# A change to a kernel

A Trainium2 kernel in Tile. Each change is traced through the code before it is run; then its result is given, and at the end why.

## The kernel

This version passes the check below. Parts that the changes do not touch are left out, as marked.

~~~python
from contextlib import ExitStack
import concourse.bass as bass
import concourse.tile as tile
from concourse import mybir
from concourse._compat import with_exitstack
F32 = mybir.dt.float32
AF = mybir.ActivationFunctionType
ALU = mybir.AluOpType
PSUM = bass.MemoryType.PSUM
NL = 4
C = 64
K = 3
EPS = 1e-8
SCALE = 1.0 / float((C * K**2) ** 0.5)
BLUR2 = [x / 32.0 for x in (1.0, 6.0, 15.0, 20.0, 15.0, 6.0, 1.0)]
@with_exitstack
def kernel_body(
    ctx: ExitStack,
    tc: tile.TileContext,
    x: bass.AP,
    x_ends: bass.AP,
    params_s: bass.AP,
# ... lines 23 to 25 left out
):
    nc = tc.nc
    NP, P, NXC = x.shape
    B = 2 * NP
    NQ = B // 4
    HB = B // 2
    NT = 9
    T, Bo = slice(0, C), slice(C, P)
    HALF = (T, Bo)
    nc_v, nc_a, nc_g = nc.vector, nc.scalar, nc.gpsimd
    ctx.enter_context(tc.manual_schedule())
    const = ctx.enter_context(tc.tile_pool(name="const", bufs=1))
    setup = ctx.enter_context(tc.tile_pool(name="setup", bufs=2))
    wd_pool = ctx.enter_context(tc.tile_pool(name="wd_pool", bufs=4))
    s_pool = ctx.enter_context(tc.tile_pool(name="s_pool", bufs=4))
    r_pool = ctx.enter_context(tc.tile_pool(name="r_pool", bufs=2))
    wf_pool = ctx.enter_context(tc.tile_pool(name="wf_pool", bufs=3))
    tpool = ctx.enter_context(tc.tile_pool(name="tpool", bufs=2))
    mpool = ctx.enter_context(tc.tile_pool(name="mpool", bufs=1))
    gpool = ctx.enter_context(tc.tile_pool(name="gpool", bufs=1))
    opool = ctx.enter_context(tc.tile_pool(name="opool", bufs=2))
    ps_conv = ctx.enter_context(tc.tile_pool(name="ps_conv", bufs=2, space=PSUM))
    ps_w = ctx.enter_context(tc.tile_pool(name="ps_w", bufs=1, space=PSUM))
    ps_y = ctx.enter_context(tc.tile_pool(name="ps_y", bufs=1, space=PSUM))
    NM = 2 * C
    N1 = 16
    PS = NM + N1 + 2 * NL
    par_s = const.tile([P, PS + NM + B - N1], F32, name="par_s")
    KC = K * C
    par = const.tile([P, 8 * KC + C], F32, name="par")
# ... lines 56 to 66 left out
    def mwT(l):
        at = C * (l - 2) if l >= 2 else PS + C * l
        return par_s[:, at : at + C]
    def styT(bs):
        at = NM if bs.stop <= N1 else PS + NM - N1
        return par_s[:, at + bs.start : at + bs.stop]
    def weights(at):
        return par[:, at : at + KC].rearrange("i (k o) -> i k o", k=K)
# ... lines 75 to 77 left out
    NX = 2
    PL = NXC // 3
    Xs = [const.tile([P, 2, NXC], F32, name=f"X{i}") for i in range(NX)]
    def load(q, planes=slice(0, 3)):
        if q < NQ:
            at = slice(planes.start * PL, planes.stop * PL)
            for c in range(2):
                nc.sync.dma_start(Xs[q % NX][:, c, at], x[2 * q + c, :, at])
    one = const.tile([P, 1], F32, name="one")
    eps = const.tile([P, 1], F32, name="eps")
    Z = const.tile([P, 384], F32, name="Z")
    E = const.tile([P, NT, C], F32, name="E")
    w1s = const.tile([P, K + 1, K, C], F32, name="w1s")
# ... lines 91 to 96 left out
    Xe = const.tile([P, B, 8], F32, name="Xe")
    def unit(pool, name):
        if pool is ps_w:
            return [pool.tile([P, 512], F32, tag=f"u{r}", name=f"{name}_{r}") for r in range(2)]
        t = pool.tile([P, 2, 512], F32, tag="u", name=name)
        return [t[:, r, :] for r in range(2)]
    NB = 340
    Y = ps_y.tile([P, 2, 512], F32, name="Y")
    def zeros_to_y(sets, n, start=True):
        for i in range(sets):
            rows = HALF[i % 2]
            for cols in HALF:
                nc.tensor.matmul(
                    Y[cols, i % 2, :n],
                    Z[rows, :C],
                    Z[rows, :n],
                    start=start,
                    stop=True,
                    skip_group_check=not start,
                )
    sc, ssq, var, dm, nw = (
        const.tile([P, NL, B], F32, name=n) for n in ("sc", "ssq", "var", "dm", "nw")
    )
    wsq = const.tile([P, NL, K, C], F32, name="wsq")
    q2 = const.tile([P, NL, C], F32, name="q2")
    mbs = const.tile([P, NL], F32, name="mbs")
    def by_layer(ps, bs):
        n = bs.stop - bs.start
        return ps[:, : NL * n].rearrange("c (l b) -> c l b", l=NL)
    def mod_matmul(bs, ps, ls=range(NL)):
        for l in ls:
            for cols in HALF:
                nc.tensor.matmul(
                    by_layer(ps, bs)[cols, l], mwT(l), styT(bs), start=True, stop=True
                )
    def mod_scale(bs, src, ls):
        m = mbs[:, ls, None].to_broadcast([P, ls.stop - ls.start, bs.stop - bs.start])
        nc_v.scalar_tensor_tensor(
            sc[:, ls, bs], by_layer(src, bs)[:, ls], SCALE, m, op0=ALU.mult, op1=ALU.add
        )
    def mod_by_layer(bs, src, dst, f):
        for l in range(NL):
            nc_a.activation(
                dst[:, l, bs], by_layer(src, bs)[:, l], f, bias=mbs[:, l : l + 1], scale=SCALE
            )
    def mod_square(bs, ls=slice(0, NL)):
        nc_v.tensor_mul(ssq[:, ls, bs], sc[:, ls, bs], sc[:, ls, bs])
    def q2_sum(ls):
        nc_v.tensor_add(q2[T, ls], wsq[T, ls, 0, :], wsq[T, ls, 1, :])
        nc_v.tensor_add(q2[T, ls], q2[T, ls], wsq[T, ls, 2, :])
    def var_matmul(bs, ps, ls=range(NL), start=True):
        for l in ls:
            first = start if isinstance(start, bool) else l == start[0]
            for cols in HALF:
                nc.tensor.matmul(
                    by_layer(ps, bs)[cols, l],
                    q2[T, l, :],
                    ssq[T, l, bs],
                    start=first,
                    stop=True,
                    skip_group_check=not first,
                )
    def var_root(bs, src, ls=slice(0, NL), dst=None, eng=nc_a):
        src = by_layer(src, bs)[:, ls]
        dst = dm[:, ls, bs] if dst is None else dst
        nc_a.activation(dst, src, AF.Abs_reciprocal_sqrt, bias=eps)
        if eng is nc_a:
            nc_a.activation(var[:, ls, bs], src, AF.Identity, bias=eps)
        else:
            eng.tensor_scalar(var[:, ls, bs], src, EPS, None, op0=ALU.add)
    d2 = const.tile([P, 16], F32, name="d2")
    n2 = const.tile([P, 16], F32, name="n2")
    def newton(v, y, n):
        nc_v.tensor_mul(n, y, v)
        nc_v.scalar_tensor_tensor(n, n, -0.5, y, op0=ALU.mult, op1=ALU.mult)
        nc_v.scalar_tensor_tensor(y, n, 1.5, y, op0=ALU.add, op1=ALU.mult)
    def first_inverse(bs, src):
        var_root(bs, src, slice(2, 3), d2[:, None], nc_v)
        newton(var[:, 2, bs], d2, n2)
    def var_newton(bs, ls=slice(0, NL)):
        newton(var[:, ls, bs], dm[:, ls, bs], nw[:, ls, bs])
    ALT, ODD, DOWN = slice(0, 4, 2), slice(1, 4, 2), (slice(3, 4), slice(1, 2))
    tA, tB, tC, t0, t0b, t0c, t3, td, tb = (
        const.tile([P, NQ, 2], F32, name=n) for n in ("tA", "tB", "tC", "t0", "t0b", "t0c", "t3", "td", "tb")
# ... lines 181 to 194 left out
    def table_A(bs, d):
        table(nc_v, tA, bs, slice(0, 4, 3), slice(1, 3), sc[:, 3, bs], d)
    def table_B(bs):
        table(nc_g, tB, bs, ALT, DOWN, sc[:, 2, bs], sc[:, 1, bs])
    def table_0(bs):
        table(nc_g, t0, bs, ALT, ODD, sc[:, 0, bs], 1.0)
    def table_0_kinds():
        for t, f in ((t0b, 1.0 / 3.0), (t0c, -2.0)):
            nc_g.tensor_scalar_mul(t, t0, f)
    def table_C(bs, eng=nc_g):
        table(eng, tC, bs, slice(0, 2), slice(2, 4), dm[:, 1, bs], dm[:, 0, bs])
    def table_3(bs):
        table(nc_g, t3, bs, ALT, ODD, dm[:, 3, bs], var[:, 3, bs])
        table(nc_g, td, bs, slice(0, 2), slice(2, 4), dm[:, 3, bs], 1.0)
    def table_b(bs):
        table(nc_g, tb, bs, slice(0, 2), slice(2, 4), oc[:, bs], 1.0)
    def blur_scale(ks):
        for i in ks:
            nc_a.activation(w1s[:, i], w1r, AF.Copy, scale=BLUR2[i])
# ... lines 214 to 236 left out
    def blur_copy(ps, engs):
        for r, (i, j) in enumerate(((0, 5), (5, NT))):
            dst, src = E[:, i:j].rearrange("c e i -> c (e i)"), ps[r][:, : (j - i) * C]
            if engs[r] is nc_a:
                nc_a.copy(dst, src)
            else:
                engs[r].tensor_copy(dst, src)
# ... lines 244 to 246 left out
    def scaled_copy(eng, dst, src, f):
        if eng is nc_a:
            nc_a.activation(dst, src, AF.Copy, scale=f)
        else:
            eng.tensor_scalar(dst, src, f, None, op0=ALU.mult)
    w3x = const.tile([P, 5, C], F32, name="w3x")
    w2n = const.tile([P, 2, C], F32, name="w2n")
    En = const.tile([P, 4, C], F32, name="En")
    def split_weights():
        nc_g.tensor_copy(w3x[:, :K], w3)
        nc_g.tensor_add(w3x[:, K:], w3[:, : K - 1], w3[:, 1:])
        nc_g.tensor_add(w2n, woi[2][:, : K - 1], woi[2][:, 1:])
        nc_g.tensor_scalar_mul(w2n, w2n, -1.0)
    def negated_taps():
        nc_g.tensor_scalar_mul(En, E[:, 1:8:2], -1.0)
    DIRECT = 3
    def scale3(q, engs=(nc_a, nc_a)):
        wd = []
        src = w3 if q < DIRECT else w3x
        n = src.shape[1]
        for j in range(2):
            t = wd_pool.tile([P, 5, C], F32, tag="wd", name=f"wd{q}_{j}")
            scaled_copy(engs[j], t[:, :n], src, tA[:, q, j : j + 1])
            wd.append(t)
        chain[q] = wd
    def tap_matmul(ps, wd, at, n, weight, taps, first=False, last=False):
        for r, rows in enumerate(HALF):
            for c, cols in enumerate(HALF):
                nc.tensor.matmul(
                    ps[r][cols, at * C : (at + n) * C],
                    weight[rows],
                    wd[c if r == 0 else 1 - c][rows, taps],
                    start=first,
                    stop=last,
                    skip_group_check=True,
                )
    def s_tiles(q):
        t = s_pool.tile([P, 2, 8, C], F32, tag="S", name=f"S{q}")
        return [t[:, r] for r in range(2)], t
    def flat(t):
        return t.rearrange("c a o -> c (a o)")
    EVEN = slice(0, K, 2)
    plain = set()
    def stage1(q, pool=None, engs=(nc_a, nc_a), between=None):
        wd = chain[q]
        ps = unit(pool or ps_w, f"psS{q}")
        plain.add(q)
        for k in range(K):
# ... lines 295 to 302 left out
    def stage1_a(q, ps=None):
        ps = ps or unit(ps_w, f"psS{q}")
        wd = chain[q]
        tap_matmul(ps, wd, 3, 2, woi[2][:, 0, :], EVEN, first=True)
        tap_matmul(ps, wd, 4, 2, woi[2][:, 2, :], EVEN)
        tap_matmul(ps, wd, 2, 1, woi[2][:, 1, :], slice(1, 2))
        st, t = s_tiles(q)
        for r in range(2):
            src = ps[r][:, 2 * C : 6 * C].rearrange("c (a o) -> c a o", o=C)
            scaled_copy(nc_a, st[r][:, 0:7:2], src, tB[:, q, r : r + 1])
        chain[q] = wd, ps, st, t
    def stage1_b(q, eng=nc_v):
# ... lines 315 to 317 left out
        for r in range(2):
# ... lines 319 to 324 left out
            )
        if eng is not nc_v:
            eng.tensor_add(t[:, :, 4], t[:, :, 4], t[:, :, 0])
        chain[q] = st
        whole[q] = t
    SHARED = 5, 6
    pshare = const.tile([P, 2, 2, C], F32, name="pshare")
# ... lines 332 to 334 left out
    def tap_differences():
        d = Ed[:, :4].rearrange("c (a b) o -> c a b o", a=2)
        for b in range(2):
            nc_g.tensor_sub(d[:, :, b], E[:, 4 * b : 4 * b + 5 : 4], E[:, 2:7:4])
        nc_g.tensor_sub(Ed[:, 4:], En[:, 1:4:2], En[:, 2:3].to_broadcast([P, 2, C]))
    def share_sums(q):
        t = whole[q]
        nc_v.tensor_add(t[:, :, 1:8:6], t[:, :, 2:4], t[:, :, 4:6])
    def chain_matmul(dst, weight, st, slots, last=False):
        for r, rows in enumerate(HALF):
            for c, cols in enumerate(HALF):
                nc.tensor.matmul(
                    dst[r][cols],
                    weight[rows],
                    st[c if r == 0 else 1 - c][rows, slots, :],
                    start=False,
                    stop=last,
                    skip_group_check=True,
                )
    def share(q, ps):
        p12, p34 = (blocks(ps, slice(i, i + 1)) for i in SHARED)
        chain_matmul(p12, E[:, 2], chain[q], slice(1, 2))
        chain_matmul(p34, E[:, 6], chain[q], slice(1, 2))
        chain_matmul(p34, En[:, 2], chain[q], slice(7, 8))
    def share_out(q, ps):
        for r, src in enumerate(blocks(ps, slice(SHARED[0], SHARED[1] + 1))):
            nc_a.copy(pshare[:, r], src)
    def share_copy(q):
        ps = unit(ps_w, f"psR{q}")
        for r in range(2):
            nc_a.copy(
                ps[r][:, 2 * C : 6 * C].rearrange("c (a b o) -> c a b o", a=2, b=2),
                pshare[:, r, :, None, :].to_broadcast([P, 2, 2, C]),
            )
        shared_ps[q] = ps
# ... lines 370 to 392 left out
    def stage2(q, pool=None, engs=(nc_a, nc_a), between=None):
        st = chain[q]
        shared = q in shared_ps
        ps = stage2_rest(q) if shared else unit(pool or ps_w, f"psR{q}")
        for n, e in enumerate(() if shared else (-2, -1, 0, 1, 2, 3, 4, 5, 6)):
            if e % 2 == 0:
# ... lines 399 to 415 left out
        t = r_pool.tile([P, 2, 10, C], F32, tag="R", name=f"R{q}")
# ... lines 417 to 420 left out
    TAPS = slice(0, 9, 3), slice(1, 9, 3), slice(2, 9, 3)
    def tap(kind, g):
        return K * g + kind
    def new_w(q):
        Wq[q] = (
            wf_pool.tile([P, 9, 2, C], F32, tag="Wf", name=f"Wf{q}"),
            wf_pool.tile([P, 3, K, 2, C], F32, tag="H", name=f"H{q}"),
        )
    def tap_shares():
        nc_g.tensor_sub(Wd[:, 0], woi[0][:, 0, :], woi[0][:, 1, :])
        nc_g.tensor_sub(Wd[:, 1], woi[0][:, 2, :], woi[0][:, 1, :])
    def blocks(ps, at):
        return [b.rearrange("c (a o) -> c a o", o=C)[:, at, :] for b in ps]
    def same_row(dst, weight, t, slots, first=False, last=False):
        for r, rows in enumerate(HALF):
            for c, cols in enumerate(HALF):
                nc.tensor.matmul(
                    dst[r][cols],
                    weight[rows],
                    t[rows, c, slots, :],
                    start=first,
                    stop=last,
                    skip_group_check=True,
                )
    def w_by_group(q, r):
        return Wq[q][0][:, :, r].rearrange("c (g k) o -> c g k o", k=K)
    def stage3_out(q, ps, kinds, engs=(nc_a, nc_a)):
        for r in range(2):
            n = len(kinds)
            src = ps[r][:, : n * K * C].rearrange("c (g k o) -> c g k o", k=n, o=C)
            dst = w_by_group(q, r)[:, :, kinds[0] : kinds[0] + n]
            scaled_copy(engs[r], dst, src, t0[:, q, r : r + 1])
    def r_sums(q, eng):
        t = chain[q]
        for r in (slice(0, 2),) if eng is nc_v else PAIR:
            eng.tensor_add(t[:, r, 7:10], t[:, r, 0:6:2], t[:, r, 1:7:2])
    shared_w = {}
    def stage3_b(q, ps, ahead):
# ... lines 459 to 466 left out
        for i, (at, weight, slots) in enumerate(plan):
            if ahead and i == len(plan) - 1:
                share(ahead, ps)
            same_row(blocks(ps, at), weight, t, slots, i == 0, i == len(plan) - 1)
# ... lines 471 to 494 left out
    def stage3(q, part, pool=None, engs=(nc_a, nc_a)):
        t = chain[q]
        ps = unit(pool or ps_w, f"psW{q}_{part}")
        if part == 0:
            new_w(q)
# ... lines 500 to 519 left out
    def identity(q):
        for r in range(2):
            nc_a.activation(x3[:, r], idn3, AF.Copy, scale=t3[:, q, r : r + 1])
    def residual(q, made):
        W = Wq[q][0]
        if made:
            v = W[:, tap(1, 1)]
            nc_v.tensor_add(v, v, x3)
            return
        for r in range(2):
            v = W[:, tap(1, 1), r, :]
            nc_v.scalar_tensor_tensor(v, idn3, t3[:, q, r : r + 1], v, op0=ALU.mult, op1=ALU.add)
    def sum_of(out, x, f, y, op=ALU.add):
        nc_v.scalar_tensor_tensor(out, x, f, y, op0=ALU.mult, op1=op)
    def taps(q):
        W, H_ = Wq[q]
        merged = (*(W[:, i] for i in TAPS), *(H_[:, i] for i in range(3)))
        return [t.rearrange("c g r o -> c g (r o)") for t in merged]
    def combine_a(q, made=False):
        chain.pop(q)
        a, b, c, h1, h2, h3 = taps(q)
        sum_of(h1, c, -2.0, a)
        residual(q, made)
        sum_of(h3, h1, 1.0 / 6.0, b)
    def combine_b(q, steps=range(3)):
        a, b, c, h1, h2, h3 = taps(q)
        plan = (h2, c, -0.5, a), (h1, b, -3.0, h2, ALU.subtract), (h2, h2, -1.0 / 3.0, b)
        for i in steps:
            sum_of(*plan[i])
    NJ = NB + 2
    Ts = {}
    Gs = {}
    A = {}
    SLOT = {0: ("T04", 0), 4: ("T04", 1), 1: ("T12", 0), 2: ("T12", 1), 3: ("T3", 0)}
    BOTH_PAIRS = slice(0, 2)
    PAIR = slice(0, 1), slice(1, 2)
    def plane(buf, i, pairs=BOTH_PAIRS):
        at = PL * (2 - i) if i < 3 else PL * 2 + 1
        return buf[:, pairs, at : at + NJ]
    def t_tile(q, tag):
        if (q, tag) not in Ts:
            Ts[q, tag] = tpool.tile([P, 2, 1 + (tag != "T3"), PL], F32, tag=tag, name=f"{tag}_{q}")
        return Ts[q, tag]
    def g_tile(q):
        if q not in Gs:
            Gs[q] = gpool.tile([P, 2, 3 * PL], F32, tag="G", name=f"G{q}")
        return Xs[q % NX], Gs[q]
    def in3(q, pairs=BOTH_PAIRS):
        if q < NQ:
            X, t = Xs[q % NX], t_tile(q, "T3")
            nc_v.tensor_sub(t[:, pairs, 0, :NJ], plane(X, 3, pairs), plane(X, 1, pairs))
    def in_g01(q, pairs=BOTH_PAIRS):
        if q < NQ:
            X, g = g_tile(q)
            sum_of(g[:, pairs, PL:], X[:, pairs, : 2 * PL], 0.5, X[:, pairs, PL:], ALU.subtract)
    def in_g2(q, pairs=BOTH_PAIRS):
        if q < NQ:
            X, g = g_tile(q)
            sum_of(plane(g, 2, pairs), plane(X, 3, pairs), 0.5, plane(X, 2, pairs), ALU.subtract)
    def in1(q, eng):
        if q < NQ:
            t, g = t_tile(q, "T12"), Gs[q]
            eng.tensor_add(t[:, :, 0, :NJ], plane(g, 2), plane(g, 1))
    def in2(q, eng):
        if q < NQ:
            t, g = t_tile(q, "T12"), Gs[q]
            eng.tensor_sub(t[:, :, 1, :NJ], plane(g, 2), plane(g, 1))
    def in04(q, pairs=BOTH_PAIRS):
        if q < NQ:
            t, g = t_tile(q, "T04"), Gs[q]
            a, b = g[:, pairs, :NJ], g[:, pairs, 2 * PL : 2 * PL + NJ]
            both = lambda v, step: bass.AP(
                v.tensor, v.offset, [*(list(d) for d in v.ap[:-1]), [step, 2], [1, NJ]]
            )
            nc_v.tensor_sub(t[:, pairs, :, :NJ], both(a, PL), both(b, 1))
    def product(q, m, ps, groups=range(K)):
        W, H_ = Wq[q]
        tag, i = SLOT[m]
        for g in groups:
            for s, rows in enumerate(HALF):
                for c, cols in enumerate(HALF):
# ... lines 601 to 604 left out
                    nc.tensor.matmul(
                        ps[s][cols, :NB],
                        w,
                        Ts[q, tag][rows, c, i, g : g + NB],
                        start=(g == 0 and m == 3),
                        stop=(g == K - 1),
                        skip_group_check=True,
                    )
    def m_tile(tag, q, bufs=1):
        return mpool.tile([P, 2, NB], F32, tag=tag, name=f"{tag}_{q}", bufs=bufs)
    m3c, y1w = {}, {}
    def parts(q):
        if isinstance(A[q], list):
            return [(slice(s, s + 1), A[q][s][:, None, :NB]) for s in range(2)]
        return [(slice(0, 2), A[q][:, :, :NB])]
    def banks(q):
        return A[q] if isinstance(A[q], list) else [A[q][:, s] for s in range(2)]
    Y_banks = [Y[:, s] for s in range(2)]
    def open_a(q):
        A[q] = ps_conv.tile([P, 2, 512], F32, tag="u", name=f"psA{q}")
        return banks(q)
    def conv3(q, pool=None):
        if pool:
            A[q] = unit(pool, f"psA{q}")
        elif q not in A:
            open_a(q)
        product(q, 3, banks(q))
    def copy_m3(q):
        m3c[q] = m_tile("m3", q)
        for s, a in parts(q):
            nc_a.copy(m3c[q][:, s], a)
    def conv1(q, *groups):
        product(q, 1, banks(q), groups or range(K))
    def sum1(q):
        y1w[q] = m_tile("y1", q, 2)
        for s, a in parts(q):
            sum_of(y1w[q][:, s], a, 2.0, m3c[q][:, s])
    def conv2(q, *groups):
        product(q, 2, banks(q), groups or range(K))
    def sum2(q, steps=(0, 1), wide=True):
        if 0 in steps:
            m3 = m3c.pop(q)
            whole = parts(q) if wide else [(s, a[:, :NB]) for s, a in enumerate(banks(q))]
            for s, a in whole:
                sum_of(Y[:, s, :NB], m3[:, s], 3.0, a)
        for s, a in parts(q) if 1 in steps else ():
            nc_v.tensor_sub(y1w[q][:, s], y1w[q][:, s], a)
    def conv4(q, *groups):
        product(q, 4, Y_banks, groups or range(K))
    def conv0(q, *groups):
        product(q, 0, banks(q), groups)
    os = {}
    def output(q, i, s, eng=nc_a):
        if q not in os:
            os[q] = opool.tile([P, 2, K, NB], F32, tag="o", name=f"o{q}")
        d3, add = td[:, q, s : s + 1], tb[:, q, s : s + 1]
        src = (banks(q)[s][:, :NB], y1w[q][:, s], Y[:, s, :NB])[i]
        dst = os[q][:, s, i]
        if eng is nc_a:
            nc_a.activation(dst, src, AF.Identity, bias=add, scale=d3)
        else:
            eng.tensor_scalar(dst, src, d3, add, op0=ALU.mult, op1=ALU.add)
    def store(q, s, planes=slice(0, K), queue=nc.sync):
        queue.dma_start(
            out[q, :, s, planes.start * NB : planes.stop * NB],
            os[q][:, s, planes].rearrange("c i j -> c (i j)"),
        )
    raw = const.tile([P, 512], F32, name="raw")
    WIDE = 6
    ends_ps = {}
    def slot(matmuls, n, ps, wide=WIDE):
        matmuls(ps)
        ends_ps[0] = ps, max(n, wide)
    def last(i, n, j):
        ps, w = ends_ps[0]
        return ps[i][:, : n * w].rearrange("c (b j) -> c b j", b=n)[:, :, :j]
    a1, b1s, c0f, c2f, Da, oc = (
        const.tile([P, B], F32, name=n) for n in ("a1", "b1s", "c0f", "c2f", "Da", "oc")
    )
    wsum = const.tile([P, 3, C], F32, name="wsum")
    cc = [const.tile([P, B], F32, name=f"cc{l}") for l in range(2)]
    def weight_sums(*layers):
        for i in layers:
            w = (woi[1], wio[2], wio[3])[i]
            nc_g.tensor_add(wsum[:, i, :], w[:, 0, :], w[:, 1, :])
            nc_g.tensor_add(wsum[:, i, :], wsum[:, i, :], w[:, 2, :])
    w0s = [woi[0]] + [const.tile([P, K, C], F32, name=f"w0s{i}") for i in range(2)]
    idn3 = const.tile([P, C], F32, name="idn3")
    x3 = const.tile([P, 2, C], F32, name="x3")
    def scaled_weights():
        for t, f in zip(w0s[1:], (1.0 / 3.0, -2.0)):
            nc_g.tensor_scalar_mul(t, woi[0], f)
        nc_g.tensor_scalar_mul(idn3, idn, 1.0 / 3.0)
    def vector_a1(bs):
        nc_g.tensor_mul(a1[:, bs], sc[:, 2, bs], sc[:, 1, bs])
    def vector_Da(bs):
        nc_g.tensor_mul(Da[:, bs], sc[:, 3, bs], dm[:, 2, bs])
    def with_bias(dst, v, l, bs):
        n = bs.stop - bs.start
        nc_g.tensor_mul(dst[:, bs], v[:, bs], bb[:, l : l + 1].to_broadcast([P, n]))
    def vector_c0(bs):
        with_bias(c0f, dm[:, 1], 0, bs)
    def vector_b1(bs):
        with_bias(b1s, sc[:, 2], 1, bs)
    def vector_c2(bs):
        with_bias(c2f, sc[:, 3], 2, bs)
    def const_matmul(l, bs, ps):
        src = c0f if l == 0 else cc[l - 1]
        for cols in HALF:
            nc.tensor.matmul(
                ps[cols, : bs.stop - bs.start], wsum[T, l, :], src[T, bs], start=True, stop=True
            )
    def const_of(l, bs):
        n = bs.stop - bs.start
        at = NB + 4 + l * n
        return Y[:, 0, at : at + n]
    def var_of(bs):
        return Y[:, 0, NB + 4 + 3 * (bs.stop - bs.start) :]
    def const_first(l, bs):
        src = c0f if l == 0 else cc[l - 1]
        for cols in HALF:
            nc.tensor.matmul(
                const_of(l, bs)[cols],
                wsum[T, l, :],
                src[T, bs],
                start=False,
                stop=True,
                skip_group_check=True,
            )
    def const_rest(l, bs, src):
        src = src[:, : bs.stop - bs.start]
        if l == 2:
            nc_v.tensor_mul(oc[:, bs], src, dm[:, 3, bs])
            nc_v.tensor_scalar(oc[:, bs], oc[:, bs], bb[:, 3:4], None, op0=ALU.add)
        else:
            add, f = ((b1s, 2.0), (c2f, 1.0))[l]
            nc_v.tensor_mul(cc[l][:, bs], src, (a1, Da)[l][:, bs])
            nc_v.scalar_tensor_tensor(
                cc[l][:, bs], add[:, bs], f, cc[l][:, bs], op0=ALU.mult, op1=ALU.add
            )
    Xm = const.tile([P, B, 8], F32, name="Xm")
    Xs0 = [Xm[:, :HB], Xm[:, HB:]]
    a0, c0, a2, c2 = (const.tile([P, HB], F32, name=n) for n in ("a0", "c0", "a2", "c2"))
    g1 = const.tile([P, 6, C], F32, name="g1")
    Ye = [const.tile([P, HB, 8], F32, name=f"Ye{s}") for s in range(2)]
    Ue = [const.tile([P, HB, 11], F32, name=f"Ue{s}") for s in range(2)]
    Ve = [const.tile([P, HB, 12], F32, name=f"Ve{s}") for s in range(2)]
    Oe = const.tile([P, B, 3], F32, name="Oe")
    def zeros():
        for t in Ye:
            nc_g.memset(t[:, :, 0:1], 0.0)
            nc_g.memset(t[:, :, 7:8], 0.0)
        for t in Ue:
            nc_g.memset(t[:, :, 0:1], 0.0)
            nc_g.memset(t[:, :, 10:11], 0.0)
        for t in Ve:
            nc_g.memset(t[:, :, 0:2], 0.0)
            nc_g.memset(t[:, :, 10:12], 0.0)
        nc_g.memset(g1, 0.0)
    def spread(t, n):
        return t[:, :, None].to_broadcast([P, t.shape[1], n])
    def blurred(g, src, k1, k3, part):
        for b, f in list(enumerate((k1, k3, k3, k1)))[2 * part : 2 * part + 2]:
            dst = g[:, b : b + K, :]
            nc_v.scalar_tensor_tensor(dst, src, f, dst, op0=ALU.mult, op1=ALU.add)
    def setup_x(h):
        bs = slice(h * HB, (h + 1) * HB)
        nc_v.tensor_tensor(Xm[:, bs], Xe[:, bs], spread(sc[:, 0, bs], 8), op=ALU.mult)
    def setup0():
        for rows, bs in ((T, slice(0, HB)), (Bo, slice(HB, B))):
            nc_v.tensor_mul(a0[rows], dm[rows, 1, bs], dm[rows, 0, bs])
            nc_v.tensor_copy(c0[rows], c0f[rows, bs])
    def setup1(part):
        blurred(g1, woi[1], 0.25, 0.75, part)
    def setup3():
        for rows, bs in ((T, slice(0, HB)), (Bo, slice(HB, B))):
            nc_v.tensor_copy(a2[rows], Da[rows, bs])
            nc_v.tensor_copy(c2[rows], c2f[rows, bs])
# ... lines 783 to 798 left out
    def ends0(ps):
        ends_matmul(
            ps, 6, K, lambda i, r, c: wio[0][:, i, :], lambda i, r, c, m: Xs0[c][:, :, i : i + m]
        )
    def rest0():
        for s in range(2):
            dst = Ye[s][:, :, 1:7]
            nc_v.tensor_tensor(dst, last(s, HB, 6), spread(a0, 6), op=ALU.mult)
    def add0(s):
        dst = Ye[s][:, :, 1:7]
        nc_v.tensor_tensor(dst, dst, spread(c0, 6), op=ALU.add)
    def ends1(part):
        n = 5 - part
        def weight(i, r, c):
            return g1[:, 2 * i + (part if c == 0 else 1 - part), :]
        def moving(i, r, c, m):
            col = 2 - i + (c + part if c else 0)
            return Ye[c][:, :, col : col + m]
        return lambda ps: ends_matmul(ps, n, K, weight, moving)
    def rest1(part):
        n = 5 - part
        for h in range(2):
            bs = slice(h * HB, (h + 1) * HB)
            dst = Ue[h][:, :, 1 + part : 10 : 2]
            nc_v.tensor_tensor(dst, last(h, HB, n), spread(a1[:, bs], n), op=ALU.mult)
    def rest1_bias(h):
        bs = slice(h * HB, (h + 1) * HB)
        dst = Ue[h][:, :, 1:10]
        nc_v.scalar_tensor_tensor(
            dst, spread(b1s[:, bs], 9), 2.0, dst, op0=ALU.mult, op1=ALU.add
        )
    def rest1_edges(h):
        bs = slice(h * HB, (h + 1) * HB)
        for rows, col in ((T, 1), (Bo, 9)):
            dst = Ue[h][rows, :, col]
            nc_v.scalar_tensor_tensor(
                dst, b1s[rows, bs], -0.25, dst, op0=ALU.mult, op1=ALU.add
            )
    def ends2(ps):
        ends_matmul(
            ps,
            8,
            K,
            lambda i, r, c: wio[2][:, i, :],
            lambda i, r, c, m: Ue[c][:, :, i + r : i + r + m],
        )
    def rest2():
        for s in range(2):
            dst = Ve[s][:, :, 2:10]
            nc_v.tensor_tensor(dst, last(s, HB, 8), spread(a2, 8), op=ALU.mult)
    def add2(s):
        dst = Ve[s][:, :, 2:10]
        nc_v.tensor_tensor(dst, dst, spread(c2, 8), op=ALU.add)
    def blur_side(s, part):
        at = (2 * s, 0, 0)[part]
        src = (Ve[s], Ue[s], Ve[s])[part][:, :, at : at + 10 - part]
        dst = (Ue[s], Ve[s], Ue[s])[part][:, :, : 9 - part]
        nc_v.tensor_tensor(dst, src[:, :, :-1], src[:, :, 1:], op=ALU.add)
    def ends3(ps):
        ends_matmul(
            ps,
            3,
            K,
            lambda i, r, c: wio[3][:, i, :],
            lambda i, r, c, m: Ue[c][:, :, i : i + 5 : 2],
            wide=3,
        )
    def rest3():
        for h in range(2):
            bs = slice(h * HB, (h + 1) * HB)
            nc_v.scalar_tensor_tensor(
                Oe[:, bs],
                last(h, HB, 3),
                0.125,
                spread(dm[:, 3, bs], 3),
                op0=ALU.mult,
                op1=ALU.mult,
            )
    def rest3_bias(half):
        rows, xs = ((T, slice(1, 4)), (Bo, slice(4, 7)))[half]
        nc_v.scalar_tensor_tensor(
            Oe[rows], Oe[rows], bb[rows, 3:4], Xe[rows, :, xs], op0=ALU.add, op1=ALU.add
        )
        nc.sync.dma_start(out_ends[rows], Oe[rows].rearrange("c b j -> c (b j)"))
    PART = slice(0, 16), slice(16, 32), slice(32, B)
    pm = [unit(ps_conv, f"psM{i}") for i in range(2)]
    BOTH = nc_a, nc_v
    LATER = slice(PART[0].stop, B)
    n_later = NL * (B - PART[0].stop)
    L2, L01, L3 = slice(2, 3), slice(0, 2), slice(3, 4)
    first = PART[0]
    psB = [Y[:, r] for r in range(2)]
    zeros_to_y(2, 384)
    zeros_to_y(2, 96, False)
    nc_v.tensor_scalar_mul(mbs, mb, SCALE)
    mod_matmul(first, pm[0][0], (2, 3))
    nc_a.activation(wsq[T, 2], wio[2][T], AF.Square)
    blur_scale(range(2))
    mod_matmul(first, pm[1][0], (0, 1))
    zeros_to_y(2, 128, False)
    mod_scale(first, pm[0][0], slice(2, 4))
    mod_square(first, L2)
    q2_sum(L2)
    var_matmul(first, pm[0][1], (2,))
    mod_scale(first, pm[1][0], L01)
    mod_square(first, L01)
    mod_square(first, L3)
    table_B(first)
    table_0(first)
    first_inverse(first, pm[0][1])
    blur_scale(range(2, 4))
    nc_a.activation(wsq[T, 3], wio[3][T], AF.Square)
    blur_matmul(psB, range(5))
    table_A(first, d2)
    scale3(0, BOTH)
    for l in range(2):
        nc_a.activation(wsq[T, l], wio[l][T], AF.Square)
    blur_copy(psB, (nc_a, nc_a))
    q2_sum(L3)
    q2_sum(L01)
    scaled_weights()
    weight_sums(0)
    def rest_of_var():
        var_matmul(first, pm[0][1], (0, 1, 3))
        mod_matmul(LATER, pm[1][1], (0, 1))
    stage1(0, None, BOTH, rest_of_var)
    in_g01(0, PAIR[0])
    scale3(1)
    scale3(2)
    def rest_of_scales():
        var_root(first, pm[0][1], eng=nc_v)
        var_newton(first)
        table_C(first, nc_v)
    stage2(0, None, BOTH, rest_of_scales)
    mod_matmul(LATER, pm[1][1], (2, 3))
    nc_a.copy(raw[:, :n_later], pm[1][1][:, :n_later])
    for of in (vector_c0, vector_a1, vector_b1, table_3, vector_Da, vector_c2):
        of(first)
    weight_sums(1, 2)
    stage1(1, ps_conv)
    in_g01(0, PAIR[1])
    in3(0)
    nc_v.memset(Xs[1][:, :, 0:1], 0.0)
    load(1)
    stage3(0, 0, None, BOTH)
    stage3(0, 1, ps_conv, BOTH)
    const_first(0, first)
    stage1(2)
    combine_a(0)
    const_rest(0, first, const_of(0, first))
    in_g2(0)
    load(NX)
    split_weights()
    in1(0, nc_v)
    combine_b(0)
    in2(0, nc_v)
    stage2(1, ps_conv)
    conv3(0)
    copy_m3(0)
    const_first(1, first)
    const_rest(1, first, const_of(1, first))
    in3(1)
    stage3(1, 0)
    mod_by_layer(LATER, raw, sc, AF.Identity)
    conv1(0)
    const_first(2, first)
    sum1(0)
    in04(0)
    const_rest(2, first, const_of(2, first))
    table_b(first)
    for of in (table_B, vector_a1, table_0, vector_b1, vector_c2):
        of(PART[1])
    negated_taps()
    stage3(1, 1)
    mod_by_layer(LATER, raw, ssq, AF.Square)
    scale3(3)
    conv2(0)
    REST = PART[2]
    SLOTS = {
        10: (ends0, 6, rest0),
        14: (ends1(0), 5, lambda: rest1(0)),
        15: (ends1(1), 4, lambda: rest1(1)),
        19: (ends2, 8, rest2),
    }
    def high(n):
        return Y[:, 1, NB + 4 : NB + 4 + n]
    SMALL = {
        1: (0, PART[1]),
        2: (1, PART[1]),
        3: (2, PART[1]),
        4: (0, REST),
        5: (1, REST),
        6: (2, REST),
    }
    def small(q):
        l, bs = SMALL[q]
        dst = high(bs.stop - bs.start)
        src = c0f if l == 0 else cc[l - 1]
        for cols in HALF:
            nc.tensor.matmul(
                dst[cols], wsum[T, l, :], src[T, bs], start=False, stop=True, skip_group_check=True
            )
    def small_rest(q):
        l, bs = SMALL[q]
        const_rest(l, bs, high(bs.stop - bs.start))
    def layers(i, j):
        return REST, slice(i, j)
    EXTRA = {
        (1, 1): lambda: (small_rest(1), tap_shares()),
        (2, 1): lambda: (small_rest(2), var_root(REST, Y[:, 0])),
        (2, 2): lambda: (table_B(REST), vector_a1(REST)),
        (3, 0): lambda: (var_newton(*layers(2, 3)), var_newton(*layers(0, 2))),
        (3, 1): lambda: (table_A(REST, dm[:, 2, REST]), small_rest(3)),
        (3, 2): lambda: (
            table_b(PART[1]),
            (table_0(REST), table_0_kinds()),
            vector_b1(REST),
            vector_c0(REST),
        ),
    }
    TABLES = {
        4: lambda: (table_C(REST), vector_c2(REST), vector_Da(REST), tap_differences()),
        5: lambda: table_3(REST),
        6: zeros,
    }
    SIDE = {
        4: lambda: var_newton(*layers(3, 4)),
        5: lambda: small_rest(4),
        6: lambda: small_rest(5),
        7: lambda: (small_rest(6), table_b(REST)),
        8: lambda: setup_x(0),
        9: lambda: setup_x(1),
        10: setup0,
        11: lambda: add0(0),
        12: lambda: add0(1),
        13: lambda: setup1(0),
        15: setup3,
        16: lambda: rest1_bias(0),
        17: lambda: rest1_bias(1),
        18: lambda: (rest1_edges(0), rest1_edges(1)),
        20: lambda: add2(0),
        21: lambda: add2(1),
        22: lambda: blur_side(0, 0),
        23: lambda: blur_side(1, 0),
        24: lambda: blur_side(0, 1),
        25: lambda: blur_side(1, 1),
        26: lambda: blur_side(0, 2),
        27: lambda: blur_side(1, 2),
    }
    LATE = {13: lambda: setup1(1)}
    def extra(*at):
        EXTRA.get(at, lambda: None)()
    def side(work, q):
        work.get(q, lambda: None)()
    AHEAD = 3
    FIRST = AHEAD + 1
    def sharing(q):
        return FIRST < q < NQ - 4
    def late(q):
        return AHEAD <= q < NQ - 2
    def outputs(q, i):
        for r in range(2):
            output(q, i, r)
            if late(q):
                store(q, r, slice(i, i + 1))
    def early_turn(q):
        n, c, s = q + 1, q + 2, q + 3 + (q >= AHEAD)
        twice = q == AHEAD
        if q == 1:
            nc.sync.dma_start(Xe, x_ends)
        stage2(c)
        sum2(q, wide=False)
        if q == 0:
            in_g01(n)
        if q == 1:
            in_g2(n)
            load(n + NX)
        combine_a(n)
        combine_b(n)
        if q == 0:
            in_g2(n)
            load(n + NX)
        conv4(q)
        if q == 0:
            var_matmul(PART[1], var_of(PART[1]), start=False)
            var_root(PART[1], var_of(PART[1]))
            var_newton(PART[1])
            table_A(PART[1], dm[:, 2, PART[1]])
            for of in (table_C, vector_c0, table_3, vector_Da):
                of(PART[1])
        if q < 2:
            in1(n, nc_v)
            in2(n, nc_v)
        for i in range(2):
            output(q, 2, i)
        if late(q):
            for i in range(2):
                store(q, i, slice(2, K))
        stage3(c, 0)
        conv3(n)
        copy_m3(n)
        extra(q, 0)
        if q in SMALL:
            l, bs = SMALL[q]
            nc_v.memset(high(bs.stop - bs.start), 0.0)
        in04(n)
        if q:
            in3(c)
        if q > 1:
            in_g01(c)
        stage3(c, 1)
        conv0(q, 0)
        if q in SMALL:
            small(q)
        if q == 2:
            var_matmul(REST, Y[:, 0], start=(0,))
        conv1(n, 0)
        if twice:
            stage1(s - 1)
        else:
            stage1_a(s)
        conv1(n, 1, 2)
        outputs(q, 1)
        if q > 1:
            in_g2(c)
            if not late(q):
                load(c + NX)
        extra(q, 1)
        sum1(n)
        if q == 0:
            in3(c)
        if q == 1:
            in_g01(c)
        conv0(q, 1)
        if twice:
            stage1_a(s)
        else:
            stage1_b(s, nc_g)
        conv0(q, 2)
        for i in range(2):
            output(q, 0, i)
        conv2(n, 0)
        if twice:
            stage1_b(s, nc_g)
        if q == 0:
            in_g01(c)
        if q == 1:
            in_g2(c)
            load(c + NX)
        if q:
            in1(c, nc_g)
            in2(c, nc_g)
        extra(q, 2)
        scale3(s + 1)
        if q == AHEAD - 1:
            scale3(s + 2)
        conv2(n, 1, 2)
        for i in range(2):
            store(q, i, slice(0, 1 if late(q) else K))
    def turn_of(q):
        n, c, s = q + 1, q + 2, q + 4
        entry = q == FIRST
        stage2(c)
        if not entry:
            identity(n)
            if s < NQ:
                scale3(s)
        if entry:
            sum2(q, wide=False)
            conv4(q)
            combine_a(n)
            r_sums(c, nc_v)
        else:
            conv2(q)
            r_sums(c, nc_g)
            sum2(q)
            in2(n, nc_g)
        side(TABLES, q)
        for i in range(3):
            load(c + 1, slice(i, i + 1))
        stage3_b(c, open_a(n), c + 1 if sharing(q) else 0)
        if entry:
            conv0(q, 0, 1)
        else:
            combine_a(n, True)
            conv4(q)
        stage3_a(c)
        combine_b(n)
        conv3(n)
        copy_m3(n)
        if entry:
            outputs(q, 2)
        else:
            conv0(q, 0)
        if s < NQ:
            stage1_a(s)
        if not entry:
            outputs(q, 2)
        in04(n)
        in_g2(c)
        if not entry:
            in_g01(c)
        side(SIDE, q)
        if q in SMALL:
            l, bs = SMALL[q]
            nc_v.memset(high(bs.stop - bs.start), 0.0)
        conv0(q, *((2,) if entry else (1, 2)))
        if entry:
            conv1(n, 0, 1)
            outputs(q, 1)
        if s < NQ:
            stage1_b(s)
        if sharing(q + 1):
            share_sums(s)
        if entry:
            in_g01(c)
        if sharing(q):
            share_copy(c + 1)
        if not entry:
            outputs(q, 1)
        outputs(q, 0)
        if q in SLOTS:
            matmuls, width, rest = SLOTS[q]
            conv1(n, 0, 1)
            slot(matmuls, width, Y_banks)
            rest()
        if s == NQ:
            slot(ends3, 3, unit(ps_w, "psE"), 3)
            rest3()
        if q in SMALL:
            small(q)
        conv1(n, *((2,) if entry or q in SLOTS else range(K)))
        sum1(n)
        in3(c)
        side(LATE, q)
        if s == NQ:
            in04(c)
        in1(c, nc_g)
    for q in range(FIRST):
        early_turn(q)
    for q in range(FIRST, NQ - 3):
        turn_of(q)
    q, n, c = NQ - 3, NQ - 2, NQ - 1
    stage2(c)
    conv2(q)
    in2(n, nc_g)
    stage3(c, 0)
    sum2(q, (0,), False)
    combine_a(n)
    sum2(q, (1,))
    conv4(q)
    combine_b(n)
    conv3(n)
    outputs(q, 2)
    copy_m3(n)
    in_g01(c)
    in_g2(c)
    in3(c)
    stage3(c, 1)
    conv0(q, 0)
    conv1(n)
    outputs(q, 1)
    sum1(n)
    combine_a(c)
    combine_b(c, (0,))
    conv0(q, 1, 2)
    outputs(q, 0)
    conv2(n)
    sum2(n, (0,), False)
    combine_b(c, (1,))
    in1(c, nc_v)
    sum2(n, (1,))
    combine_b(c, (2,))
    in2(c, nc_v)
    q, n = NQ - 2, NQ - 1
    conv3(n)
    copy_m3(n)
    conv4(q, 0, 1)
    for i in range(2):
        output(q, 1, i)
    conv1(n)
    sum1(n)
    conv4(q, 2)
    for i in range(2):
        output(q, 2, i)
        store(q, i, slice(1, K))
    in04(n, PAIR[0])
    in04(n, PAIR[1])
    rest3_bias(0)
    conv0(q, 0)
    conv2(n)
    conv0(q, 1, 2)
    sum2(n, wide=False)
    for i in range(2):
        output(q, 0, i)
        store(q, i, slice(0, 1))
    q = NQ - 1
    for i, queue in enumerate((nc.sync, nc_a)):
        output(q, 1, i, nc_v)
        store(q, i, slice(1, 2), queue)
    rest3_bias(1)
    conv4(q)
    for i, (eng, queue) in enumerate(zip(BOTH, (nc.sync, nc_a))):
        output(q, 2, i, eng)
        store(q, i, slice(2, K), queue)
    conv0(q, *range(K))
    for i, (eng, queue) in enumerate(zip(BOTH, (nc_a, nc.sync))):
        output(q, 0, i, eng)
        store(q, i, slice(0, 1), queue)
def kernel(x, cond_512, L0_cond_weights, L0_cond_biases, L0_cond_mod_w, L0_cond_mod_b):
    import numpy as np
    import concourse.bacc as bacc
    from concourse.bass_utils import run_bass_kernel_spmd
    x, cond, wts, bs, mw, mb = (
        np.asarray(a)
        for a in (x, cond_512, L0_cond_weights, L0_cond_biases, L0_cond_mod_w, L0_cond_mod_b)
    )
    B, _, L = x.shape
    zero = np.zeros_like(x[:, :, :1])
    ends = np.stack(
        [np.concatenate(e, 2) for e in ((zero, x[:, :, :7]), (x[:, :, L - 7 :], zero))]
    )
    NBL = 170
    PL = 2 * NBL + 4
    pad = np.pad(x, ((0, 0), (0, 0), (1, 3 * PL - 1 - L)))
    planes = pad.reshape(B, C, PL, 3).transpose(0, 1, 3, 2)[:, :, ::-1]
    twice = lambda a: np.concatenate([a, a], 0)
    flat = lambda a: a.reshape(C, -1)
    mod = mw.transpose(2, 0, 1)
    by_in, by_out = wts.transpose(0, 2, 3, 1), wts.transpose(0, 1, 3, 2)
    ins = {
        "x": planes.reshape(B // 2, 2 * C, 3 * PL),
        "x_ends": ends.transpose(0, 2, 1, 3).reshape(2 * C, -1, 8),
        "params_s": np.concatenate(
            [
                mod[:, 2],
                mod[:, 3],
                cond.T[:, :16],
                twice(mb.T),
                twice(bs.T),
                mod[:, 0],
                mod[:, 1],
                cond.T[:, 16:],
            ],
            1,
        ),
        "params": np.concatenate(
            [
                flat(w)
                for w in (
                    by_in[2],
                    by_in[1][:, ::-1],
                    np.eye(C, dtype=np.float32),
                    by_in[3],
                    by_out[2],
                    by_in[0],
                    by_in[1],
                    by_out[0],
                    by_out[1],
                )
            ],
            1,
        ),
    }
    nc = bacc.Bacc("TRN2", target_bir_lowering=False, num_devices=1)
    arrays, args = {}, []
    for name, a in ins.items():
        a = np.ascontiguousarray(a)
        arrays[f"in_{name}"] = a
        args.append(
            nc.dram_tensor(f"in_{name}", a.shape, mybir.dt.from_np(a.dtype), kind="ExternalInput").ap()
        )
    for i, shape in enumerate(([B // 4, 2 * C, 2, 6 * NBL], [2 * C, B * 3])):
        args.append(nc.dram_tensor(f"out_{i}", shape, F32, kind="ExternalOutput").ap())
    with tile.TileContext(nc) as tc:
        kernel_body(tc, *args)
    r = run_bass_kernel_spmd(nc, [arrays], core_ids=[0])
    rows, sides = (np.asarray(r.results[0][f"out_{i}"]) for i in range(2))
    rows = rows.reshape(B // 4, 2, C, 2, 3, 2 * NBL)
    rows = rows.transpose(0, 1, 3, 2, 5, 4).reshape(B, C, 6 * NBL)
    sides = sides.reshape(2, C, B, 3).transpose(0, 2, 1, 3)
    return np.concatenate([sides[0], rows[:, :, : L - 6], sides[1]], 2)
~~~

## The check

Each version is built for the chip and then run in the instruction-level simulator with its race detector on. The run must end, and the outputs must be finite and agree with the reference within bounds. A version can fail by a data race, a semaphore race, a deadlock, NaN or inf, wrong values, a read of memory that it has not written, or a refusal by the build. The simulator fills memory that was never written with NaN and refuses most reads of bytes that still belong to an earlier tile. Tile gives a tile its slot at its first write; tiles of one tag take their slots in the order in which the code first writes them, while other ready work may be reordered; a deadlock over slots is found when the kernel is built. The race detector takes semaphore waits and drains, with what follows from them, as order. Queue order serves between TensorE's matmuls and transposes, except in the row-tile case below; on another engine it does not order a compute instruction's write after an earlier compute instruction's read, whatever the distance. It also counts as data races, when nothing orders them, two engines on one PSUM bank and 32-partition quadrant, reads included; two matmuls from different row tiles of one tiling mode into one bank and quadrant; and two Pool instructions in which different Q7 cores both read or both write the same 16 partitions, the cores being counted from each operand's start partition. A wait on an engine's compute instruction covers its earlier compute instructions. Most reads of SBUF or PSUM bytes last written under another tensor's name are refused, padding included.

## Change 1, to the kernel above

~~~diff
--- before.py
+++ after.py
@@ -1052,6 +1052,7 @@
         work.get(q, lambda: None)()
     AHEAD = 3
     FIRST = AHEAD + 1
+    SPREAD = 8
     def sharing(q):
         return FIRST < q < NQ - 4
     def late(q):
@@ -1198,7 +1199,8 @@
         in_g2(c)
         if not entry:
             in_g01(c)
-        side(SIDE, q)
+        if q < SPREAD or q in SLOTS:
+            side(SIDE, q)
         if q in SMALL:
             l, bs = SMALL[q]
             nc_v.memset(high(bs.stop - bs.start), 0.0)
@@ -1230,6 +1232,8 @@
         conv1(n, *((2,) if entry or q in SLOTS else range(K)))
         sum1(n)
         in3(c)
+        if q >= SPREAD and q not in SLOTS:
+            side(SIDE, q)
         side(LATE, q)
         if s == NQ:
             in04(c)
~~~

### Trace

1. The diff, hunk by hunk.
   - Hunk 1 adds the Python constant `SPREAD = 8`; it touches no buffer.
   - Hunk 2 guards the early `side(SIDE, q)` in `turn_of` with `q < SPREAD or q in SLOTS`.
   - Hunk 3 adds a second `side(SIDE, q)` after `in3(c)` and before `side(LATE, q)`, under `q >= SPREAD and q not in SLOTS`.
   - Const tiles written by moved entries: Xm, Ye, Ue, Ve, g1. No new tile, tag, bank or semaphore is named.

2. Does each entry still run exactly once? The second condition is the complement of the first. q=4..7 stay early; q=8 fails `8 < 8` and moves; q=10, 14, 15, 19 are in SLOTS and stay early. Moved: 8, 9, 11, 12, 13, 16, 17, 18 and 20 to 27. No entry is lost or doubled. `SPREAD` is distinct from the function `spread`, and is bound before any turn runs.

3. What is the last turn? `range(FIRST, NQ - 3)` ends at NQ-4, where `s == NQ` issues `ends3`. That call now precedes a late side in the same turn, so a last turn of 27 would put `blur_side(1, 2)` after its reader. ends2 uses n=8 over HB columns groups, and `last` views `n * w` = 8·HB columns of one 512-column bank, so HB ≤ 64 and NQ ≤ 32. Entry 27 must run for the passing code, so NQ ≥ 31. The batch itself is not printed. `zeros_to_y(2, 384)` equals 4·(B-32), the span of `var_matmul(REST, Y[:, 0])`, at B=128; this fits NQ=32 and a last turn of 28. With that value SIDE has no entry 28 and the question closes; at NQ=31 it would not.

4. First moved trips, q=8 and 9. `setup_x(h)` writes `Xm[:, bs]` from Xe and sc. Its reader is ends0 at q=10, through `Xs0 = [Xm[:, :HB], Xm[:, HB:]]`. The end of turn 9 still precedes turn 10, so ends0 finds both halves written. Xe was loaded in early turn 1, and sc is complete well earlier.

5. q=11 and 12: `add0` adds c0 into Ye columns 1:7. rest0 wrote those columns in q=10, setup0 wrote c0 in q=10 (unmoved). The first reader is `ends1(0)` at q=14. Nothing in the crossed part of these turns names Ye.

6. q=13: `setup1(0)` applies blocks b=0, 1 to g1, and LATE's `setup1(1)` applies b=2, 3. The destinations overlap, since `g[:, b : b + K]` covers 1:4 and 2:5. The new call stands before `side(LATE, q)`, so the accumulation keeps its order; the two groups are merely adjacent now on VectorE. The Trainium skill says that DRAIN alone does not protect a same-engine read-after-write and that a wait is needed. Both are ordinary tile accesses on g1, outside any critical section, so the framework tracks that dependency and emits the wait. The same code already chains such in-place writes within `blurred`.

7. A middle group, q=16 to 18: `rest1_bias` and then `rest1_edges` modify Ue, whose two interleaved column sets were written by rest1 at 14 and 15. ends2 reads Ue at 19. Bias 0, bias 1, edges remain in that order, and all finish being issued before 19.

8. q=20 to 27: add2 alters Ve after rest2 at 19. blur_side part 0 reads Ve and writes Ue, part 1 reads Ue and writes Ve, part 2 reads Ve and writes Ue. Ue's reader ends2 is at 19, and Tile carries the write-after-read dependency from those matmuls. At q=27 the last Ue half is written; ends3 reads it at q=28.

9. Do the crossed calls share bytes with the moved ones? They are conv0, stage1_b, share_sums, share_copy, outputs, conv1, sum1 and in3. They name the tiles W, H, T, S, X, wd, w2n, tB, td, tb, pshare, m3, y1, o and the PSUM tiles. The memset of `high` needs q ≤ 6, where nothing moved. The slot calls need q in SLOTS, also unmoved.

10. Can VectorE waits make a cycle? The moved entries touch only const tiles with one slot each, so no slot release is involved. Their producers lie in earlier turns, so later placement adds no wait on a successor. They use no PSUM, hence no bank collision.

11. Operand legality: each moved VectorE instruction is unchanged. Half-row forms in `rest1_edges` take both b1s and Ue from the same half, so no two SBUF inputs start in different quadrants.

12. Forecast: the riskiest access is the Ue write at q=27 against ends3. It is closed by the last turn being 28 at B=128. With the g1 order preserved, a pass is expected.

Verdict before the run: it passes the check (chance of passing: 95 in 100).

### Result

The version passed the check.

## Why change 1 passed

A near version read memory that it had not written, or went out of bounds:

~~~text
RuntimeError: Attempt to read data for sbuf tensor a0_161 (id: 54) accessed memory that's uninitialized
~~~

From that version to this one:

~~~diff
--- before.py
+++ after.py
@@ -1200,5 +1200,5 @@
         if not entry:
             in_g01(c)
-        if q < SPREAD:
+        if q < SPREAD or q in SLOTS:
             side(SIDE, q)
         if q in SMALL:
@@ -1233,5 +1233,5 @@
         sum1(n)
         in3(c)
-        if q >= SPREAD:
+        if q >= SPREAD and q not in SLOTS:
             side(SIDE, q)
         side(LATE, q)
~~~

The tightest pair lies inside one turn. At q=10 `SIDE` holds `10: setup0`, which is the only printed writer of `a0`: `nc_v.tensor_mul(a0[rows], dm[rows, 1, bs], dm[rows, 0, bs])`. `SLOTS` holds `10: (ends0, 6, rest0)`, and `rest0` reads `spread(a0, 6)` in the same turn.

The slot's `rest()` stands between the early place of `side(SIDE, q)` and the new late place. The order holds only because q=10 keeps the early place, through `if q < SPREAD or q in SLOTS:`, and is barred from the late one by `q not in SLOTS`.

The near version lacked both terms. There 10 is not below 8, so `setup0` ran after `sum1(n)` and `in3(c)`, behind the `rest0` that reads its result. The message names `a0_161` as uninitialized; the reader is likely `rest0`, the only printed one.

The rule comes from the code and the message: dependencies follow the order in which accesses are written, so a read placed ahead of its first write has no writer to depend on. The other entry in a slot turn, `15: setup3`, feeds `rest2` at 19 and would survive the move. Moved entries have their readers in later turns, or, for `setup1(0)`, later in the same turn.

On a chip. No chip run of this version is shown, and a pass in the simulator leaves that open.

The trace in hindsight. The forecast was right. One sentence of step 9 is too wide: it says that the slot calls need `q in SLOTS`, but `slot(ends3, 3, unit(ps_w, "psE"), 3)` runs under `s == NQ`; step 3 had covered that turn. Step 2 decided it by keeping q=10 early, and the recount agrees: 8, 9, 11, 12, 13, 16 to 18 and 20 to 27 move.

The trace did not say why q=10 has to stay. Step 5 names `c0` from `setup0` but not `a0`, which `rest0` reads in that same turn. Step 12 chose the write at q=27 as riskiest, while the near run points at q=10.

Step 3 infers B=128 from `zeros_to_y(2, 384)`; the batch is not printed. The pass fits a last turn of 28, since at 27 `ends3` would precede the last blur. Step 9 leaned on partly left-out `stage1_b` and `product`.

To carry over. When a side task is moved later within a loop turn, list for each index every tile that it writes and check for a reader in the same turn between the old place and the new one, one-time scale tiles such as `a0` included.
